# A change to a kernel

A Trainium2 kernel in raw Bass. Each change is traced through the code before it is run; then its result is given, and at the end why.

## The inputs

The reference program's inputs, by name, type and shape:

~~~text
x: float32 [3327, 128]
adj: float32 [3327, 3327]
L0_gnn_gcn_w: float32 [128, 128]
L0_gnn_gcn_b: float32 [128]
L0_gnn_ln_g: float32 [128]
L0_gnn_ln_b: float32 [128]
L0_gnn_w_in: float32 [128, 512]
L0_gnn_conv_w: float32 [256, 4]
L0_gnn_conv_b: float32 [256]
L0_gnn_w_xp: float32 [256, 40]
L0_gnn_w_dt: float32 [8, 256]
L0_gnn_b_dt: float32 [256]
L0_gnn_A_log: float32 [256, 16]
L0_gnn_D_skip: float32 [256]
L0_gnn_w_out: float32 [256, 128]
L1_gnn_W: float32 [128, 128]
L2_gnn_gat_W: float32 [3, 128, 128]
L2_gnn_gat_a: float32 [3, 256, 1]
L2_gnn_edge_Wih: float32 [384, 128]
L2_gnn_edge_Whh: float32 [384, 128]
L2_gnn_edge_bih: float32 [384]
L2_gnn_edge_bhh: float32 [384]
L2_gnn_node_Wih: float32 [384, 128]
L2_gnn_node_Whh: float32 [384, 128]
L2_gnn_node_bih: float32 [384]
L2_gnn_node_bhh: float32 [384]
L3_gnn_W1: float32 [64, 128]
L3_gnn_W2: float32 [64, 64]
L3_gnn_W3: float32 [64, 128]
L3_gnn_U1: float32 [2, 128, 128]
L3_gnn_U2: float32 [2, 128, 128]
L3_gnn_ln_g: float32 [128]
L3_gnn_ln_b: float32 [128]
~~~

## The kernel

This version passes the check below. Parts that the changes do not touch are left out, as marked.

~~~python
# ... lines 1 to 3 stand in the diff
F32 = mybir.dt.float32
BF16 = mybir.dt.bfloat16
I32 = mybir.dt.int32
ACT = mybir.ActivationFunctionType
ALU = mybir.AluOpType
AX = mybir.AxisListType.X
ds = bass.ds
N = 3327
P = 128
T = (N + P - 1) // P
NP = T * P
CW = 416
NCH = NP // CW
PW = 2 * P
NPC = NP // PW
BANK = 512
GROUPS = [(g, min(4, T - 4 * g)) for g in range((T + 3) // 4)]
DI = 256
DS = 16
DR = 8
HEADS = 3
# ... lines 25 to 31 stand in the diff
    def __init__(self, nc, name, ctx):
        self.nc, self.name, self.ctx, self.all, self.block = nc, name, ctx, [], None
    def sb(self, what, shape, dt=F32):
        return self.ctx.enter_context(self.nc.sbuf_tensor(f"{self.name}_{what}", shape, dt))
    def ps(self, what, shape, dt=F32):
        return self.ctx.enter_context(self.nc.psum_tensor(f"{self.name}_{what}", shape, dt))
    def sem(self, what):
        self.all.append(self.nc.alloc_semaphore(name=f"{self.name}_{what}"))
        return self.all[-1]
    def sems(self, what, n):
        return [self.sem(f"{what}{b}") for b in range(n)]
class Counter:
    def __init__(self, eng, sem):
        self.eng, self.sem, self.base, self.n, self.outer = eng, sem, 0, 0, []
    def __call__(self, op):
        op.then_inc(self.sem, 1)
        self.n += 1
        self.eng.wait_ge(self.sem, self.base + self.n)
    @contextmanager
    def loop(self, rounds, per):
        with self.eng.Fori(0, rounds) as i:
            self.outer.append((self.base, self.n))
            self.base, self.n = self.base + self.n + i * per, 0
            yield i
            assert self.n == per, f"a round counts {self.n}, not {per}"
        base, n = self.outer.pop()
        self.base, self.n = base, n + rounds * per
def signal(eng, op, sem, value):
    op.then_inc(sem, 1)
    eng.wait_ge(sem, value + 1)
def opens(eng, *sems):
    for s in sems:
        for one in s if isinstance(s, (list, tuple)) else (s,):
            eng.sem_inc(one, 1)
def apart(eng):
    eng.nop(nofuse=True)
@contextmanager
def stage(nc, name):
    with ExitStack() as ctx:
        st = Stage(nc, name, ctx)
# ... lines 72 to 75 left out
def pairs(eng, count, body):
    with eng.Fori(0, count // 2) as i:
        body(i, 0)
        body(i, 1)
    if count % 2:
        body(count // 2, 0)
def layer_norm(nc, k, name, src, dst, relu, scale=None, shift=None):
    with stage(nc, name) as st:
        mean, var = st.ps("mean", [P, 2, BANK]), st.ps("var", [P, 2, BANK])
        xc, sq, sd, rs = (st.sb(w, [P, 2, CW]) for w in ("xc", "sq", "sd", "rs"))
        s_mean, s_xc, s_sq, s_var, s_sd, s_out = (st.sems(w, 2) for w in ("mean", "xc", "sq", "var", "sd", "out"))
        s_v = st.sem("v")
# ... lines 88 to 90 left out
        def _(pe):
            opens(pe, s_mean, s_var)
            with pe.Fori(0, NCH // 2) as i:
                for b in range(2):
                    pe.wait_ge(s_xc[b], i + 1)
                    pe.matmul(mean[:, b, :CW], k.avg[:], src[:, cols(i, b)], start=True, stop=True).then_inc(s_mean[b], 1)
                for b in range(2):
                    pe.wait_ge(s_sq[b], i + 2)
                    pe.wait_ge(s_sd[b], i + 1)
                    pe.matmul(var[:, b, :CW], k.avg[:], sq[:, b, :], start=True, stop=True).then_inc(s_var[b], 1)
        @st.block.vector
        def _(v):
            opens(v, s_xc, s_out)
            own = Counter(v, s_v)
            per = 2 if relu else 6
# ... lines 106 to 131 left out
def by_tiles(nc, name, emit, place, width=P, scale=None):
    with stage(nc, name) as st:
        ps = st.ps("ps", [P, len(GROUPS), BANK])
        s_full, s_out = st.sems("full", len(GROUPS)), st.sems("out", 2)
        @st.block.tensor
        def _(pe):
            opens(pe, s_full)
            for g, n in GROUPS:
                for q in range(n):
                    op = emit(pe, ps[:, g, q * width:(q + 1) * width], 4 * g + q)
                op.then_inc(s_full[g], 1)
        def copies(eng, who):
            opens(eng, s_out[who])
            count = 0
            for g, n in GROUPS:
                if g % 2 != who:
                    continue
                eng.wait_ge(s_full[g], 2)
# ... lines 150 to 158 left out
            eng.wait_ge(s_out[who], count + 1)
# ... lines 160 to 168 left out
def rows_times(nc, k, name, src, w, dst, scale=None):
    by_tiles(nc, name, lambda pe, out, t: pe.matmul(out, src[:, t * P:(t + 1) * P], w, start=True, stop=True),
             rows_of(dst), scale=scale)
def spread(nc, k, name, vec, dst):
    with stage(nc, name) as st:
        diag = st.sb("diag", [P, T, P])
        ps = st.ps("ps", [P, len(GROUPS), BANK])
        s_diag, s_full, s_out = st.sem("diag"), st.sem("full"), st.sem("out")
        @st.block.vector
        def _(v):
            opens(v, s_diag)
            for t in range(T):
                v.tensor_scalar(diag[:, t, :], k.ident[:], vec[:, t:t + 1], None, ALU.mult).then_inc(s_diag, 1)
        @st.block.tensor
        def _(pe):
            opens(pe, s_full)
            for g, n in GROUPS:
                pe.wait_ge(s_diag, 4 * g + n + 1)
                pe.matmul(ps[:, g, 0:n * P], k.ones[:], diag[:, 4 * g:4 * g + n, :], start=True, stop=True).then_inc(s_full, 1)
        @st.block.scalar
        def _(a):
            opens(a, s_out)
            for g, n in GROUPS:
                a.wait_ge(s_full, g + 2)
                a.activation(rows_of(dst)(g, n), ps[:, g, 0:n * P], ACT.Copy).then_inc(s_out, 1)
            a.wait_ge(s_out, len(GROUPS) + 1)
# ... lines 195 to 201 left out
def vec_columns():
    at, found = 0, {}
    for name, n in VECS:
        found[name] = at
        at += n
    return found, at
VCOL, NVEC = vec_columns()
def setup(nc, k, d):
    with stage(nc, "setup") as st:
# ... lines 211 to 213 left out
        ps = st.ps("ps", [P, 7, BANK])
        small = st.ps("small", [P, 2 * HEADS])
        s_c, s_x, s_w, s_v, s_m = st.sem("const"), st.sem("x"), st.sem("w"), st.sem("vec"), st.sem("m")
        s_t, s_copy, s_wa, s_own, s_a = st.sem("t"), st.sem("copy"), st.sem("wa"), st.sem("own"), st.sem("act")
# ... lines 218 to 220 left out
        def _(sp):
# ... lines 222 to 225 left out
            sp.dma_start(xr[0:N - full * P, full, :], x[full * P:N, :]).then_inc(s_x, 16)
# ... lines 227 to 275 left out
        def _(v):
# ... lines 277 to 287 left out
            for g, n in GROUPS:
                v.wait_ge(s_t, g + 2)
                own(v.tensor_copy(k.XT[:, 4 * g * P:(4 * g + n) * P], ps[:, g, 0:n * P]))
                v.sem_inc(s_copy, 1)
            for g in range((NW + 3) // 4):
                n = min(4, NW - 4 * g)
                v.wait_ge(s_t, 7 + g + 2)
                for q in range(n):
                    j = 4 * g + q
                    rows, width = (DA if j == AT_W2 else P), (DA if j >= AT_W1 else P)
# ... lines 298 to 302 left out
        def _(pe):
# ... lines 304 to 306 left out
            for g, n in GROUPS:
                for q in range(n):
                    op = pe.transpose(ps[:, g, q * P:(q + 1) * P], xr[:, 4 * g + q, :], k.ident[:])
                op.then_inc(s_t, 1)
            pe.wait_ge(s_w, 16 * (len(WEIGHTS) + 4) + 1)
            for g in range((NW + 3) // 4):
                pe.wait_ge(s_copy, g + 2)
                for q in range(min(4, NW - 4 * g)):
                    j = 4 * g + q
                    rows, width = (DA if j >= AT_W1 else P), (DA if j == AT_W2 else P)
                    op = pe.transpose(ps[0:width, g, q * P:q * P + rows], wr[0:rows, j, 0:width], k.ident[0:rows, 0:rows])
                op.then_inc(s_t, 1)
# ... lines 319 to 322 left out
def adjacency_and_gcn(nc, k, adj, adjT):
    with stage(nc, "gcn") as st:
        row = st.sb("row", [P, 2, NP])
        AT = st.sb("AT", [P, 2, T, PW])
        junk = st.sb("junk", [P, NP], BF16)
        pick = st.sb("pick", [P, P])
        ps, acc = st.ps("ps", [P, 7, BANK]), st.ps("acc", [P, 2, PW])
        s_pad, s_own = st.sem("pad"), st.sem("own")
        s_row, s_deg, s_min = st.sems("row", 2), st.sems("deg", 2), st.sems("min", 2)
        s_tr, s_ev = st.sems("tr", 7), st.sems("ev", 7)
        s_acc, s_agg, s_diag, s_store = st.sems("acc", 2), st.sems("agg", 2), st.sems("diag", 2), st.sems("store", 2)
        @st.block.sync
        def _(sp):
            opens(sp, s_row)
            sp.wait_ge(s_pad, 2)
            def body(i, b):
                c = 2 * i + b
                for r in range(2):
                    sp.wait_ge(s_tr[6], 2 * c + r + 1)
# ... lines 342 to 345 left out
                    if isinstance(c, int) and c == NPC - 1 and r == 1:
                        n = N - (T - 1) * P
                        sp.dma_start(row[0:n, r, 0:N], adj[(T - 1) * P:N, :]).then_inc(s_row[r], 16)
                    else:
                        sp.dma_start(row[:, r, 0:N], adj[ds((2 * c + r) * P, P), :]).then_inc(s_row[r], 16)
            pairs(sp, NPC, body)
        @st.block.gpsimd
        def _(g):
            opens(g, s_pad)
            g.memset(row[:, :, N:NP], 0.0).then_inc(s_pad, 1)
        @st.block.tensor
        def _(pe):
            opens(pe, s_tr, s_acc)
            def body(i, b):
                c = 2 * i + b
                for r in range(2):
                    pe.wait_ge(s_row[r], 16 * (c + 1) + 1)
                    for g, n in GROUPS:
                        pe.wait_ge(s_ev[g], 2 * c + r + 1)
# ... lines 365 to 384 left out
        def _(v):
            opens(v, s_min, s_diag, s_ev[0::2])
            own = Counter(v, s_own)
            def body(i, b):
# ... lines 389 to 395 left out
                for r in range(2):
                    block = AT[:, b, ds(2 * c + r, 1), r * P:(r + 1) * P].rearrange("p o w -> p (o w)")
                    own(v.scalar_tensor_tensor(pick[:], block, 1.0, k.ident[:], ALU.mult, ALU.mult,
                                               accum_out=k.dn[:, ds(2 * c + r, 1)]))
# ... lines 400 to 405 left out
        def _(a):
            opens(a, s_deg, s_agg, s_store, s_ev[1::2])
            def body(i, b):
# ... lines 409 to 416 left out
                signal(a, a.activation(k.OT[:, ds(c * PW, PW)], acc[:, b, :], ACT.Relu,
                                       bias=k.vec[:, VCOL["L0_gnn_gcn_b"]:VCOL["L0_gnn_gcn_b"] + 1]), s_agg[b], i + 1)
# ... lines 419 to 423 left out
def inspect_adjacency(nc, k):
    with stage(nc, "inspect") as st:
        root, low, rowlow = st.sb("root", [P, T]), st.sb("low", [P, 1]), st.sb("rowlow", [1, 1])
        ps = st.ps("ps", [1, P])
        s_deg, s_root, s_low, s_t, s_own = st.sem("deg"), st.sem("root"), st.sem("low"), st.sem("t"), st.sem("own")
# ... lines 429 to 441 left out
        def _(a):
            opens(a, s_root)
            a.wait_ge(s_deg, 2)
            signal(a, a.activation(root[:], k.deg[:], ACT.Sqrt), s_root, 1)
        @st.block.tensor
        def _(pe):
            opens(pe, s_t)
            pe.wait_ge(s_low, 2)
            pe.transpose(ps[:], low[:], k.ident[:]).then_inc(s_t, 1)
def mamba_inputs(nc, k):
    with stage(nc, "min") as st:
# ... lines 453 to 460 left out
        s_own, s_act = st.sem("own"), st.sem("act")
# ... lines 462 to 545 left out
def mamba_scan(nc, k):
    with stage(nc, "scan") as st:
        dA, dB, H = (st.sb(w, [P, 2, 2, CW]) for w in ("dA", "dB", "H"))
        last = st.sb("last", [P, DS, 2])
# ... lines 550 to 553 left out
        s_bb, s_cc, s_dA, s_scan, s_dB, s_hc, s_y = (st.sems(w, 2) for w in ("bb", "cc", "dA", "scan", "dB", "hc", "y"))
        s_yz, s_wo, s_xt, s_own = st.sem("yz"), st.sem("wo"), st.sem("xt"), st.sem("own")
# ... lines 556 to 558 left out
        def _(pe):
            opens(pe, s_bb, s_cc, s_y, s_wo)
            with pe.Fori(0, NCH) as i:
# ... lines 562 to 569 left out
                for n in range(DS):
# ... lines 571 to 577 left out
                    op.then_inc(s_y[n % 2], 1)
# ... lines 579 to 584 left out
        def _(a):
            opens(a, s_dA)
            with a.Fori(0, NCH) as i:
                cols = ds(i * CW, CW)
                for n in range(DS):
                    b, u = n % 2, i * HALF + n // 2
                    a.wait_ge(s_scan[b], u + 1)
                    apart(a)
                    a.activation(dA[:, b, 0, :], k.DT[:, 0, cols], ACT.Exp, scale=k.alog[:, 0, n:n + 1]).then_inc(s_dA[b], 1)
                    a.activation(dA[:, b, 1, :], k.DT[:, 1, cols], ACT.Exp, scale=k.alog[:, 1, n:n + 1]).then_inc(s_dA[b], 1)
        @st.block.vector
        def _(v):
# ... lines 597 to 599 left out
            with own.loop(NCH, 2 * DS + 2) as i:
                cols = ds(i * CW, CW)
                for n in range(DS):
# ... lines 603 to 610 left out
                    v.wait_ge(s_y[b], u + 1)
                    signal(v, v.tensor_tensor(HC[:, b], H[:, b], cc[:, b:b + 1, :CW].to_broadcast([P, 2, CW]), ALU.mult), s_hc[b], u + 1)
                for b in range(2):
                    v.wait_ge(s_y[b], (i + 1) * HALF + 1)
# ... lines 615 to 620 left out
def adjacency_pass(nc, k, name, adjT, finish, per, signs=None):
    with stage(nc, name) as st:
        AT = st.sb("AT", [P, 2, T, PW])
        acc = st.ps("acc", [P, 2, BANK])
        if signs:
            mask = st.sb("mask", [P, 2, T, PW], BF16)
            sacc = st.ps("sacc", [18, 2, BANK])
            s_mask, s_sacc, s_sout = st.sems("mask", 2), st.sems("sacc", 2), st.sems("sout", 2)
        s_load, s_clear, s_acc, s_out = st.sems("load", 2), st.sems("clear", 2), st.sems("acc", 2), st.sems("out", 2)
        s_own = st.sem("own")
        @st.block.sync
        def _(sp):
            opens(sp, s_load)
            def body(i, b):
                sp.wait_ge(s_acc[b], i + 1)
                if signs:
                    apart(sp)
                    sp.wait_ge(s_mask[0], 2 * i + b + 1)
                    sp.wait_ge(s_mask[1], 2 * i + b + 1)
                sp.dma_start(AT[:, b], adjT[ds(2 * i + b, 1)].rearrange("o p t w -> p (o t) w")).then_inc(s_load[b], 16)
            pairs(sp, NPC, body)
        @st.block.tensor
        def _(pe):
            opens(pe, s_acc, *([s_sacc] if signs else []))
            def body(i, b):
# ... lines 646 to 653 left out
                op.then_inc(s_acc[b], 1)
# ... lines 655 to 663 left out
        def _(v):
            opens(v, s_clear, s_out, *([s_mask] if signs else []))
            own = Counter(v, s_own)
            def body(i, b):
# ... lines 668 to 676 left out
                v.wait_ge(s_acc[b], i + 2)
# ... lines 678 to 685 left out
        if signs:
            @st.block.scalar
            def _(a):
                opens(a, s_sout)
                def body(i, b):
                    c = 2 * i + b
                    for s in range(2):
                        a.wait_ge(s_sacc[s], c + 2)
                        signal(a, a.activation(signs[s][:, ds(c * PW, PW)], sacc[:, s, :PW], ACT.Copy), s_sout[s], c + 1)
                pairs(a, NPC, body)
def gru(nc, k, name, sup, w, bi, bh, weight):
    with stage(nc, name) as st:
        ps = st.ps("ps", [P, 2, 4, BANK])
        rg, zg, nt, ng, o = (st.sb(x, [P, 2, CW]) for x in ("r", "z", "nt", "ng", "o"))
        s_ps, s_rz, s_nt, s_n, s_out = (st.sems(x, 2) for x in ("ps", "rz", "nt", "n", "out"))
        s_own = st.sem("own")
# ... lines 702 to 745 left out
def split_gat_vectors(nc, k, V):
    with stage(nc, "split") as st:
        rest = st.sb("rest", [P, T, 6])
        s_own = st.sem("own")
        @st.block.vector
        def _(v):
            own = Counter(v, s_own)
            for part in range(3):
                own(v.tensor_copy(k.V3[:, :, 6 * part:6 * part + 6], V[:]))
                own(v.tensor_tensor(rest[:], V[:], k.V3[:, :, 6 * part:6 * part + 6], ALU.subtract))
                own(v.tensor_copy(V[:], rest[:]))
def attention_logits(nc, k, h, Gp, Gm, E):
    with stage(nc, f"elog{h}") as st:
        ps = st.ps("ps", [P, 2, 2, BANK])
        s_ps, s_out = st.sems("ps", 2), st.sems("out", 2)
        @st.block.tensor
        def _(pe):
            opens(pe, s_ps)
            with pe.Fori(0, NCH // 2) as i:
                for b in range(2):
                    cols = ds((2 * i + b) * CW, CW)
                    pe.wait_ge(s_out[b], 2 * i + 1)
                    for s, (x, y) in enumerate(((Gp, Gm), (Gm, Gp))):
                        pe.matmul(ps[:, b, s, :CW], k.gsel[:, 2 * h, :], x[:, cols], start=True, stop=False)
                        op = pe.matmul(ps[:, b, s, :CW], k.gsel[:, 2 * h + 1, :], y[:, cols], start=False, stop=True)
                    op.then_inc(s_ps[b], 1)
        @st.block.vector
        def _(v):
            opens(v, s_out)
            own = Counter(v, st.sem("own"))
            with own.loop(NCH // 2, 4) as i:
                for b in range(2):
                    cols = ds((2 * i + b) * CW, CW)
                    v.wait_ge(s_ps[b], i + 2)
                    for s in range(2):
                        own(v.tensor_scalar(E[:, s, cols], ps[:, b, s, :CW], 0.2, None, ALU.mult))
                        signal(v, v.tensor_tensor(E[:, s, cols], E[:, s, cols], ps[:, b, s, :CW], ALU.max), s_out[b], 2 * i + s + 1)
def attention_head(nc, k, h, adj, E, SUP):
    with stage(nc, f"head{h}") as st:
# ... lines 785 to 787 left out
        ps, acc = st.ps("ps", [P, 7, BANK]), st.ps("acc", [P, P])
        s_pad, s_own = st.sem("pad"), st.sem("own")
        s_row, s_L, s_P, s_PA = (st.sems(w, 2) for w in ("row", "L", "P", "PA"))
        s_tr, s_ev = st.sems("tr", 7), st.sem("ev")
        s_acc, s_sup = st.sem("acc"), st.sem("sup")
        HT2 = T // 2
        @st.block.gpsimd
        def _(g):
            opens(g, s_pad)
            g.memset(row[:, :, N:NP], 0.0).then_inc(s_pad, 1)
        @st.block.sync
        def _(sp):
            opens(sp, s_row)
            sp.wait_ge(s_pad, 2)
            def body(i):
                for b in range(2):
                    sp.wait_ge(s_PA[b], i + 1)
                    if isinstance(i, int) and b == 1:
                        n = N - (T - 1) * P
                        sp.dma_start(row[0:n, b, 0:N], adj[(T - 1) * P:N, :]).then_inc(s_row[b], 16)
                    else:
                        sp.dma_start(row[:, b, 0:N], adj[ds((2 * i + b) * P, P), :]).then_inc(s_row[b], 16)
            with sp.Fori(0, HT2 - 1) as i:
                body(i)
            body(HT2 - 1)
        @st.block.vector
        def _(v):
# ... lines 815 to 817 left out
            with own.loop(HT2, 8) as i:
                for b in range(2):
# ... lines 820 to 824 left out
                    v.wait_ge(s_tr[6], 2 * i + 1)
# ... lines 826 to 839 left out
                for b in range(2):
# ... lines 841 to 843 left out
                    v.wait_ge(s_acc, 2 * i + b + 2)
# ... lines 845 to 851 left out
        def _(a):
            opens(a, s_P, s_ev)
            with a.Fori(0, HT2) as i:
                def exps(b):
                    a.wait_ge(s_L[b], i + 2)
                    signal(a, a.activation(L[:, b, :], L[:, b, :], ACT.Exp, bias=ml[:, b:b + 1], accum_out=rs[:, b, 0:1]), s_P[b], i + 1)
                exps(0)
                exps(1)
                for b in range(2):
                    a.wait_ge(s_acc, 2 * i + b + 1)
                    for g, n in GROUPS:
                        a.wait_ge(s_tr[g], 2 * i + b + 2)
                        signal(a, a.activation(PT[:, 4 * g:4 * g + n, :], ps[:, g, 0:n * P].rearrange("p (t w) -> p t w", w=P), ACT.Copy),
                               s_ev, (2 * i + b) * 7 + g + 1)
        @st.block.tensor
        def _(pe):
            opens(pe, s_tr, s_acc)
            with pe.Fori(0, HT2) as i:
                for b in range(2):
                    pe.wait_ge(s_PA[b], i + 2)
                    pe.wait_ge(s_ev, (2 * i + b) * 7 + 1)
                    for g, n in GROUPS:
                        for q in range(n):
                            j = 4 * g + q
                            op = pe.transpose(ps[:, g, q * P:(q + 1) * P], L[:, b, j * P:(j + 1) * P], k.ident[:])
                        op.then_inc(s_tr[g], 1)
                    pe.wait_ge(s_sup, 2 * i + b + 1)
                    pe.wait_ge(s_ev, (2 * i + b + 1) * 7 + 1)
                    for j in range(T):
                        op = pe.matmul(acc[:], k.SW[:, j, :], PT[:, j, :], start=j == 0, stop=j == T - 1)
                    op.then_inc(s_acc, 1)
def queries_and_keys(nc, k, name, src, QT, KT):
    with stage(nc, name) as st:
        ps = st.ps("ps", [P, 3, BANK])
        q1 = st.sb("q1", [DA, CW])
        s_a, s_q1, s_q, s_copy = st.sem("a"), st.sem("q1"), st.sem("q"), st.sem("copy")
        @st.block.tensor
        def _(pe):
            opens(pe, s_a, s_q)
            with pe.Fori(0, NCH) as i:
                cols = ds(i * CW, CW)
                pe.wait_ge(s_copy, 2 * i + 1)
                pe.matmul(ps[0:DA, 0, :CW], k.wt[:, AT_W1, 0:DA], src[:, cols], start=True, stop=True)
                pe.matmul(ps[0:DA, 1, :CW], k.wt[:, AT_W3, 0:DA], src[:, cols], start=True, stop=True).then_inc(s_a, 1)
                pe.wait_ge(s_q1, i + 2)
                apart(pe)
                pe.matmul(ps[0:DA, 2, :CW], k.wt[0:DA, AT_W2, 0:DA], q1[:], start=True, stop=True).then_inc(s_q, 1)
        @st.block.scalar
        def _(a):
            opens(a, s_q1, s_copy)
            with a.Fori(0, NCH) as i:
                cols = ds(i * CW, CW)
                a.wait_ge(s_a, i + 2)
                signal(a, a.activation(q1[:], ps[0:DA, 0, :CW], ACT.Copy), s_q1, i + 1)
                signal(a, a.activation(KT[:, cols], ps[0:DA, 1, :CW], ACT.Copy), s_copy, 2 * i + 1)
# ... lines 907 to 1003 stand in the diff
        s_ps, s_out = st.sems("ps", 2), st.sems("out", 2)
        @st.block.tensor
        def _(pe):
            opens(pe, s_ps)
            with pe.Fori(0, NCH // 2) as i:
                for b in range(2):
                    pe.wait_ge(s_out[b], i + 1)
                    for n, (w, x) in enumerate(terms):
                        op = pe.matmul(ps[:, b, :CW], w, x[:, ds((2 * i + b) * CW, CW)], start=n == 0, stop=n == len(terms) - 1)
                    op.then_inc(s_ps[b], 1)
        @st.block.vector
        def _(v):
            opens(v, s_out)
            with v.Fori(0, NCH // 2) as i:
                for b in range(2):
                    cols = ds((2 * i + b) * CW, CW)
                    v.wait_ge(s_ps[b], i + 2)
                    signal(v, v.tensor_tensor(Z[:, cols], first[:, cols], ps[:, b, :CW], ALU.add), s_out[b], i + 1)
def program(nc, d, out, probes=()):
    adjT = nc.dram_tensor("adjT", (NPC, P, T, PW), F32).ap()
    probes = dict(probes)
    def probe(name, buf):
        if name in probes:
            with stage(nc, "probe_" + name) as st:
                s = st.sem("s")
                @st.block.sync
                def _(sp):
                    opens(sp, s)
                    sp.dma_start(probes[name], buf[:]).then_inc(s, 16)
                    sp.wait_ge(s, 17)
    with ExitStack() as ctx:
        def sb(name, shape, dt=F32):
            return ctx.enter_context(nc.sbuf_tensor(name, shape, dt))
        k = Kept()
        k.XT, k.HT, k.OT = sb("XT", [P, NP]), sb("HT", [P, NP]), sb("OT", [P, NP])
        k.ident, k.nident, k.avg, k.ones = (sb(n, [P, P]) for n in ("ident", "nident", "avg", "ones"))
        k.eps, k.vec, k.wt, k.gatw = sb("eps", [P, 1]), sb("vec", [P, NVEC]), sb("wt", [P, NW, P]), sb("gatw", [P, HEADS, P])
        k.wa, k.gsel = sb("wa", [P, 2 * HEADS]), sb("gsel", [18, 6, P])
        k.deg, k.rdeg, k.dinv, k.dn, k.least = (sb(n, [P, T]) for n in ("deg", "rdeg", "dinv", "dn", "least"))
        k.negative = sb("negative", [1, 1], I32)
        with ExitStack() as early:
# ... lines 1045 to 1052 left out
            with nc.sbuf_tensor("SW0", [P, T, P], F32) as k.SW:
# ... lines 1054 to 1068 left out
        with nc.sbuf_tensor("DB", [P, NP], F32) as DB:
# ... lines 1070 to 1076 left out
        with nc.sbuf_tensor("Gp", [18, NP], F32) as Gp, nc.sbuf_tensor("Gm", [18, NP], F32) as Gm:
            with nc.sbuf_tensor("V", [P, T, 6], F32) as V, nc.sbuf_tensor("V3", [P, T, 18], BF16) as k.V3:
# ... lines 1079 to 1084 left out
            with nc.sbuf_tensor("DNB", [P, NP], F32) as DNB:
                spread(nc, k, "spread2", k.dn, DNB)
                gru(nc, k, "gru1", k.OT, AT_EDGE, VCOL["L2_gnn_edge_bih"], VCOL["L2_gnn_edge_bhh"], DNB)
            with nc.sbuf_tensor("E2", [P, 2, NP], F32) as E2:
# ... lines 1089 to 1092 left out
        with nc.sbuf_tensor("DNB2", [P, NP], F32) as DNB:
# ... lines 1094 to 1099 left out
        with nc.sbuf_tensor("ZT", [P, NP], F32) as ZT, nc.sbuf_tensor("Xa", [P, T, P], F32) as Xa:
            src = k.HT
            for n in range(2):
                with nc.sbuf_tensor(f"QT{n}", [DA, NP], F32) as QT, nc.sbuf_tensor(f"KT{n}", [DA, NP], F32) as KT:
# ... lines 1104 to 1109 left out
                with nc.sbuf_tensor(f"RB{n}", [P, NP], F32) as RB:
# ... lines 1111 to 1113 left out
                if n == 0:
                    to_rows(nc, k, "xfrows", k.OT, k.SW)
                    with nc.sbuf_tensor("XaT", [P, NP], F32) as XaT:
# ... lines 1117 to 1119 left out
                else:
                    with nc.sbuf_tensor("XbT", [P, NP], F32) as XbT:
# ... lines 1122 to 1126 left out
def copy_all(nc, k, name, src, dst, scale=1.0):
    with stage(nc, name) as st:
        s = st.sem("s")
# ... lines 1130 to 1132 left out
def finish(nc, k, out):
    with stage(nc, "add") as st:
        s = st.sem("s")
        st.block.vector(lambda v: (opens(v, s), signal(v, v.tensor_tensor(k.XT[:], k.XT[:], k.HT[:], ALU.add), s, 1)))
    to_rows(nc, k, "outrows", k.XT, k.SW)
    with stage(nc, "store") as st:
        s = st.sem("s")
        full = N // P
        @st.block.sync
        def _(sp):
            opens(sp, s)
            sp.dma_start(out[0:full * P, :].rearrange("(t p) d -> p t d", p=P), k.SW[:, 0:full, :]).then_inc(s, 16)
            sp.dma_start(out[full * P:N, :], k.SW[0:N - full * P, full, :]).then_inc(s, 16)
            sp.wait_ge(s, 33)
# ... lines 1147 to 1165 left out
~~~

## The check

Each version is built for the chip and then run in the instruction-level simulator with its race detector on. The run must end, and the outputs must be finite and agree with the reference within bounds. A version can fail by a data race, a semaphore race, a deadlock, NaN or inf, wrong values, a read of memory that it has not written, or a refusal by the build. The simulator fills memory that was never written with NaN and refuses most reads of bytes that still belong to an earlier tile.

## Change 1, to the kernel above

~~~diff
--- before.py
+++ after.py
@@ -1,3 +1,4 @@
+import math
 from contextlib import ExitStack, contextmanager
 import concourse.bass as bass
 from concourse import mybir
@@ -25,7 +26,6 @@
 DA = 64
 MASKED = -9e15
 TOP_P = 0.9
-SEARCH = 24
 class Kept:
     pass
 class Stage:
@@ -907,97 +907,275 @@
                 a.wait_ge(s_q, i + 2)
                 signal(a, a.activation(QT[:, cols], ps[0:DA, 2, :CW], ACT.Copy), s_copy, 2 * i + 2)
 def top_p_attention(nc, k, name, QT, KT, X, Y):
-    LOWEST = -10.43
-    WIDTH = 10.5
+    LOWEST, HIGHEST = -10.43, 0.07
+    ROUNDS, BISECTIONS = 6, 40
+    Q = T // 2
+    E = W = None
     with stage(nc, name) as st:
-        Z, E = st.sb("Z", [P, 2, NP]), st.sb("E", [P, 2, NP])
+        E, W = st.sb("E", [P, 2, 2, NP]), k.OT
         PT, qs, junk = st.sb("PT", [P, T, P]), st.sb("qs", [DA, 2, P]), st.sb("junk", [P, NP], BF16)
-        mx, nmx, S, lo, cand, mass, step, goal, rm, ge = (
-            st.sb(w, [P, 2]) for w in ("mx", "nmx", "S", "lo", "cand", "mass", "step", "goal", "rm", "ge"))
-        lg, ps, acc = st.ps("lg", [P, 4, BANK]), st.ps("ps", [P, 3, BANK]), st.ps("acc", [P, P])
-        s_q, s_lg, s_z, s_max, s_E, s_A = (st.sems(w, n) for w, n in (("q", 2), ("lg", 4), ("z", 4), ("max", 2), ("E", 2), ("A", 2)))
-        s_tr, s_ev, s_acc, s_y, s_own = st.sem("tr"), st.sem("ev"), st.sem("acc"), st.sem("y"), st.sem("own")
-        H2 = T // 2
-        @st.block.tensor
-        def _(pe):
-            opens(pe, s_lg, s_tr, s_acc)
-            with pe.Fori(0, H2) as i:
-                for b in range(2):
-                    pe.wait_ge(s_q[b], i + 2)
+        part = st.sb("part", [P, 2, 2, NCH])
+        mx, nmx, mu, S, lnS, goal, rS, r4, rm = (st.sb(w, [P, 2, 2]) for w in ("mx", "nmx", "mu", "S", "lnS", "goal", "rS", "r4", "rm"))
+        t, d = st.sb("t", [P, 2, 2]), st.sb("d", [P, 2, 2])
+        F, f, gain, mid, away, far, width, hit, dd, dt, s2, sg = (
+            st.sb(w, [P, 2]) for w in ("F", "f", "gain", "mid", "away", "far", "width", "hit", "dd", "dt", "s2", "sg"))
+        bracket, side = st.sb("bracket", [P, 2, 2]), st.sb("side", [P, 2, 2], I32)
+        e, half, tau, extra = st.sb("e", [P, 2]), st.sb("half", [P, 2]), st.sb("tau", [P, 2]), st.sb("extra", [P, 2])
+        below, above, thr, open_ = (st.sb(w, [P, 2]) for w in ("below", "above", "thr", "open"))
+        top, cum, keep = st.sb("top", [P, 2, 8]), st.sb("cum", [P, 2, 8]), st.sb("keep", [P, 2, 8])
+        one8, count, some = st.sb("one8", [P, 8]), st.sb("count", [1, 1]), st.sb("some", [1, 1], I32)
+        lg, ps, acc, flag = st.ps("lg", [P, 3, BANK]), st.ps("ps", [P, 3, BANK]), st.ps("acc", [P, P]), st.ps("flag", [1, 2])
+        s_q, s_lg, s_z, s_max, s_E, s_lnS, s_A, s_tr, s_ev, s_acc, s_y = (
+            st.sem(w) for w in ("q", "lg", "z", "max", "E", "lnS", "A", "tr", "ev", "acc", "y"))
+        s_t, s_tau, s_extra, s_s2, s_sg, s_open, s_flag, s_own, s_pool, s_rare = (
+            st.sem(w) for w in ("t", "tau", "extra", "s2", "sg", "open", "flag", "own", "pool", "rare"))
+        def over_pairs(eng, body, own=None, per=0):
+            body(0, 0)
+            with (own.loop(Q // 2 - 1, 2 * per) if own else eng.Fori(0, Q // 2 - 1)) as i:
+                body(2 * i + 1, 1)
+                body(2 * i + 2, 0)
+            body(Q - 2, (Q - 2) % 2)
+            body(Q - 1, (Q - 1) % 2)
+        def is_last(p):
+            return isinstance(p, int) and p == Q - 1
+        def is_first(p):
+            return isinstance(p, int) and p == 0
+        @st.block.tensor
+        def _(pe):
+            opens(pe, s_lg, s_tr, s_acc, s_flag)
+            def logits(p):
+                for q in range(2):
+                    pe.wait_ge(s_q, 2 * p + q + 2)
                     for j in range(NCH):
-                        m = j % 4
-                        pe.wait_ge(s_z[m], 2 * (2 * i + b) + j // 4 + 1)
-                        pe.matmul(lg[:, m, :CW], qs[:, b, :], KT[:, j * CW:(j + 1) * CW], start=True, stop=True).then_inc(s_lg[m], 1)
-                for b in range(2):
-                    u = 2 * i + b
-                    pe.wait_ge(s_A[b], i + 2)
+                        n = NCH * (2 * p + q) + j
+                        pe.wait_ge(s_z, max(n - 2, 0) + 1 if isinstance(n, int) else n - 1)
+                        pe.matmul(lg[:, j % 3, :CW], qs[:, q, :], KT[:, j * CW:(j + 1) * CW], start=True, stop=True).then_inc(s_lg, 1)
+            def products(p, b):
+                for q in range(2):
+                    u = 2 * p + q
+                    pe.wait_ge(s_A, u + 2)
                     for g, n in GROUPS:
                         pe.wait_ge(s_ev, 7 * u + max(0, g - 2) + 1)
-                        for q in range(n):
-                            j = 4 * g + q
-                            op = pe.transpose(ps[:, g % 3, q * P:(q + 1) * P], E[:, b, j * P:(j + 1) * P], k.ident[:])
+                        for r in range(n):
+                            j = 4 * g + r
+                            op = pe.transpose(ps[:, g % 3, r * P:(r + 1) * P], E[:, b, q, j * P:(j + 1) * P], k.ident[:])
                         op.then_inc(s_tr, 1)
                     pe.wait_ge(s_y, u + 1)
                     pe.wait_ge(s_ev, 7 * (u + 1) + 1)
                     for j in range(T):
                         op = pe.matmul(acc[:], PT[:, j, :], X[:, j, :], start=j == 0, stop=j == T - 1)
                     op.then_inc(s_acc, 1)
+            def body(p, b):
+                if not is_first(p):
+                    products(p - 1, 1 - b)
+                if not is_last(p):
+                    logits(p + 1)
+                pe.wait_ge(s_open, p + 2)
+                apart(pe)
+                pe.matmul(flag[:], k.ones[:, 0:1], open_[:], start=True, stop=True).then_inc(s_flag, 1)
+            logits(0)
+            over_pairs(pe, body)
+            products(Q - 1, (Q - 1) % 2)
         @st.block.scalar
         def _(a):
-            opens(a, s_q, s_z, s_E, s_ev, s_y)
-            with a.Fori(0, H2) as i:
-                for b in range(2):
-                    u = 2 * i + b
-                    a.wait_ge(s_lg[3], 4 * i + 1)
-                    signal(a, a.activation(qs[:, b, :], QT[:, ds(u * P, P)], ACT.Copy), s_q[b], i + 1)
-                    a.wait_ge(s_A[b], i + 1)
+            opens(a, s_q, s_z, s_E, s_lnS, s_ev, s_y)
+            def exponentials(p, b):
+                for q in range(2):
+                    u = 2 * p + q
+                    a.wait_ge(s_lg, (NCH * (u - 1) if not isinstance(u, int) or u > 1 else 0) + 1)
+                    signal(a, a.activation(qs[:, q, :], QT[:, ds(u * P, P)], ACT.Copy), s_q, u + 1)
+                if not isinstance(p, int) or p > 1:
+                    a.wait_ge(s_tr, 14 * (p - 1) + 1)
+                for q in range(2):
+                    u = 2 * p + q
                     for j in range(NCH):
-                        m = j % 4
-                        a.wait_ge(s_lg[m], 2 * u + j // 4 + 2)
-                        signal(a, a.activation(Z[:, b, j * CW:(j + 1) * CW], lg[:, m, :CW], ACT.Copy), s_z[m], 2 * u + j // 4 + 1)
-                    a.wait_ge(s_max[b], i + 2)
-                    a.wait_ge(s_tr, 14 * i + 1)
-                    signal(a, a.activation(E[:, b, 0:N], Z[:, b, 0:N], ACT.Exp, bias=nmx[:, b:b + 1], accum_out=S[:, b:b + 1]), s_E[b], i + 1)
-                for b in range(2):
-                    u = 2 * i + b
+                        a.wait_ge(s_lg, NCH * u + j + 2)
+                        n = min(CW, N - j * CW)
+                        signal(a, a.activation(E[:, b, q, j * CW:j * CW + n], lg[:, j % 3, :n], ACT.Copy,
+                                               accum_out=part[:, b, q, j:j + 1]), s_z, NCH * u + j + 1)
+                for q in range(2):
+                    a.wait_ge(s_max, 2 * p + q + 2)
+                    signal(a, a.activation(E[:, b, q, 0:N], E[:, b, q, 0:N], ACT.Exp, bias=nmx[:, b, q:q + 1],
+                                           accum_out=S[:, b, q:q + 1]), s_E, 2 * p + q + 1)
+                signal(a, a.activation(lnS[:, b, :], S[:, b, :], ACT.Ln), s_lnS, p + 1)
+            def results(p, b):
+                for q in range(2):
+                    u = 2 * p + q
                     a.wait_ge(s_acc, u + 1)
                     for g, n in GROUPS:
                         a.wait_ge(s_tr, 7 * u + g + 2)
                         signal(a, a.activation(PT[:, 4 * g:4 * g + n, :], ps[:, g % 3, 0:n * P].rearrange("p (t w) -> p t w", w=P), ACT.Copy),
                                s_ev, 7 * u + g + 1)
                     a.wait_ge(s_acc, u + 2)
-                    signal(a, a.activation(Y[:, ds(u, 1), :].rearrange("p o w -> p (o w)"), acc[:], ACT.Copy, scale=rm[:, b:b + 1]), s_y, u + 1)
+                    signal(a, a.activation(Y[:, ds(u, 1), :].rearrange("p o w -> p (o w)"), acc[:], ACT.Copy, scale=rm[:, b, q:q + 1]), s_y, u + 1)
+            def body(p, b):
+                if not is_first(p):
+                    results(p - 1, 1 - b)
+                if not is_last(p):
+                    exponentials(p + 1, 1 - b)
+            exponentials(0, 0)
+            over_pairs(a, body)
+            results(Q - 1, (Q - 1) % 2)
+        @st.block.gpsimd
+        def _(g):
+            opens(g, s_tau, s_extra, s_sg)
+            own = Counter(g, s_pool)
+            own(g.memset(e[:], 2.718281828459045))
+            own(g.memset(half[:], 0.5))
+            def spread_of(p):
+                g.wait_ge(s_s2, p + 2)
+                signal(g, g.tensor_tensor(sg[:], s2[:], half[:], ALU.pow), s_sg, p + 1)
+            def body(p, b):
+                for r in range(ROUNDS + 1):
+                    n = (ROUNDS + 1) * p + r + 1
+                    g.wait_ge(s_t, n + 1)
+                    apart(g)
+                    x = t[:, r % 2, :] if r < ROUNDS else bracket[:, 1, :]
+                    signal(g, g.tensor_tensor(tau[:], e[:], x, ALU.pow), s_tau, n)
+                    if r < ROUNDS - 1:
+                        if r:
+                            own(g.tensor_tensor(dt[:], t[:, r % 2, :], t[:, 1 - r % 2, :], ALU.subtract))
+                        signal(g, g.tensor_tensor(extra[:], tau[:], r4[:, b, :], ALU.mult), s_extra, (ROUNDS - 1) * p + r + 1)
+                if not is_last(p):
+                    spread_of(p + 1)
+            spread_of(0)
+            over_pairs(g, body, own, ROUNDS - 2)
         @st.block.vector
         def _(v):
-            opens(v, s_max, s_A)
+            opens(v, s_max, s_A, s_t, s_s2, s_open)
             own = Counter(v, s_own)
-            own(v.memset(E[:, :, N:NP], 0.0))
-            with own.loop(H2, 2 + 3 + 7 * SEARCH + 4) as i:
-                for b in range(2):
-                    for m in range(4):
-                        v.wait_ge(s_z[m], 2 * (2 * i + b) + 3)
-                    own(v.tensor_reduce(mx[:, b:b + 1], Z[:, b, 0:N], AX, ALU.max))
-                    signal(v, v.tensor_scalar(nmx[:, b:b + 1], mx[:, b:b + 1], -1.0, None, ALU.mult), s_max[b], i + 1)
-                for b in range(2):
-                    v.wait_ge(s_E[b], i + 2)
-                own(v.tensor_scalar(goal[:], S[:], TOP_P, None, ALU.mult))
-                own(v.tensor_scalar(lo[:], mx[:], LOWEST, None, ALU.add))
-                own(v.memset(step[:], WIDTH / 2))
+            own(v.memset(E[:, :, :, N:NP], 0.0))
+            own(v.memset(W[:, N:NP], 0.0))
+            own(v.memset(one8[:], 1.0))
+            def maxima(p, b):
+                for q in range(2):
+                    v.wait_ge(s_z, NCH * (2 * p + q + 1) + 1)
+                    own(v.tensor_reduce(mx[:, b, q:q + 1], E[:, b, q, 0:N], AX, ALU.max))
+                    signal(v, v.tensor_scalar(nmx[:, b, q:q + 1], mx[:, b, q:q + 1], -1.0, None, ALU.mult), s_max, 2 * p + q + 1)
+                own(v.tensor_reduce(mu[:, b, :], part[:, b], AX, ALU.add))
+                own(v.scalar_tensor_tensor(mu[:, b, :], mu[:, b, :], 1.0 / N, nmx[:, b, :], ALU.mult, ALU.add))
+            def first_guess(p, b):
+                v.wait_ge(s_E, 2 * p + 3)
+                v.wait_ge(s_lnS, p + 2)
+                own(v.reciprocal(rS[:, b, :], S[:, b, :]))
+                own(v.tensor_scalar(r4[:, b, :], rS[:, b, :], 4.0, None, ALU.mult))
+                own(v.tensor_scalar(goal[:, b, :], S[:, b, :], TOP_P, None, ALU.mult))
+                own(v.tensor_tensor(s2[:], lnS[:, b, :], mu[:, b, :], ALU.subtract))
+                signal(v, v.tensor_scalar(s2[:], s2[:], -math.log(N), 0.005, ALU.add, ALU.max), s_s2, p + 1)
+                own(v.scalar_tensor_tensor(f[:], s2[:], 2.0, mu[:, b, :], ALU.mult, ALU.add))
+                own(v.memset(bracket[:, 0, :], LOWEST))
+                own(v.memset(bracket[:, 1, :], HIGHEST))
+                v.wait_ge(s_sg, p + 2)
+                own(v.tensor_scalar(gain[:], sg[:], math.sqrt(2) / 0.1755, None, ALU.mult))
+                own(v.scalar_tensor_tensor(f[:], sg[:], -1.28 * math.sqrt(2), f[:], ALU.mult, ALU.add))
+                signal(v, v.tensor_scalar(t[:, 0, :], f[:], -10.2, -0.01, ALU.max, ALU.min), s_t, (ROUNDS + 1) * p + 1)
+            def search_round(p, b, r):
+                n = (ROUNDS + 1) * p + r + 1
+                now, last = r % 2, 1 - r % 2
+                v.wait_ge(s_tau, n + 1)
+                for q in range(2):
+                    own(v.scalar_tensor_tensor(junk[:, 0:N], E[:, b, q, 0:N], tau[:, q:q + 1], E[:, b, q, 0:N],
+                                               ALU.is_ge, ALU.mult, accum_out=F[:, q:q + 1]))
+                own(v.tensor_tensor(f[:], F[:], rS[:, b, :], ALU.mult))
+                own(v.tensor_scalar(side[:, 0, :], f[:], TOP_P, None, ALU.is_ge))
+                own(v.tensor_scalar(side[:, 1, :], f[:], TOP_P, None, ALU.is_lt))
+                for end in range(2):
+                    op = v.copy_predicated(bracket[:, end, :], side[:, end, :], t[:, now, :])
+                    if r < ROUNDS - 1 or end == 0:
+                        own(op)
+                    else:
+                        signal(v, op, s_t, n + 1)
+                if r == ROUNDS - 1:
+                    return
+                v.wait_ge(s_extra, (ROUNDS - 1) * p + r + 2)
+                own(v.scalar_tensor_tensor(d[:, now, :], extra[:], -TOP_P, f[:], ALU.add, ALU.add))
+                if r:
+                    own(v.tensor_tensor(dd[:], d[:, now, :], d[:, last, :], ALU.subtract))
+                    own(v.scalar_tensor_tensor(dd[:], dd[:], -1.0, dd[:], ALU.mult, ALU.max))
+                    own(v.tensor_scalar(dd[:], dd[:], 1e-9, None, ALU.max))
+                    own(v.reciprocal(dd[:], dd[:]))
+                    own(v.scalar_tensor_tensor(far[:], dt[:], -1.0, dt[:], ALU.mult, ALU.max))
+                    own(v.tensor_tensor(far[:], far[:], dd[:], ALU.mult))
+                    own(v.scalar_tensor_tensor(far[:], gain[:], 1.0 / 3.0, far[:], ALU.mult, ALU.max))
+                    own(v.scalar_tensor_tensor(gain[:], gain[:], 3.0, far[:], ALU.mult, ALU.min))
+                own(v.tensor_tensor(far[:], d[:, now, :], gain[:], ALU.mult))
+                own(v.tensor_tensor(far[:], far[:], t[:, now, :], ALU.add))
+                own(v.tensor_tensor(mid[:], bracket[:, 0, :], bracket[:, 1, :], ALU.add))
+                own(v.tensor_tensor(width[:], bracket[:, 1, :], bracket[:, 0, :], ALU.subtract))
+                own(v.scalar_tensor_tensor(mid[:], mid[:], 0.5, far[:], ALU.mult, ALU.subtract))
+                own(v.scalar_tensor_tensor(away[:], mid[:], -1.0, mid[:], ALU.mult, ALU.max))
+                own(v.scalar_tensor_tensor(hit[:], away[:], 2.0, width[:], ALU.mult, ALU.is_ge))
+                own(v.tensor_tensor(mid[:], mid[:], hit[:], ALU.mult))
+                signal(v, v.tensor_tensor(t[:, last, :], far[:], mid[:], ALU.add), s_t, n + 1)
+            def bisect(b):
+                n = 0
+                v.sem_clear(s_rare)
+                for op in (lambda: v.memset(thr[:], 0.0), lambda: v.memset(width[:], 0.5)):
+                    op().then_inc(s_rare, 1)
+                v.wait_ge(s_rare, 2)
+                with v.Fori(0, BISECTIONS):
+                    v.sem_clear(s_rare)
+                    v.tensor_tensor(tau[:], thr[:], width[:], ALU.add).then_inc(s_rare, 1)
+                    v.wait_ge(s_rare, 1)
+                    for q in range(2):
+                        v.scalar_tensor_tensor(junk[:, 0:N], E[:, b, q, 0:N], tau[:, q:q + 1], E[:, b, q, 0:N],
+                                               ALU.is_ge, ALU.mult, accum_out=F[:, q:q + 1]).then_inc(s_rare, 1)
+                        v.wait_ge(s_rare, 2 + q)
+                    v.tensor_tensor(hit[:], F[:], goal[:, b, :], ALU.is_ge).then_inc(s_rare, 1)
+                    v.wait_ge(s_rare, 4)
+                    v.tensor_tensor(hit[:], hit[:], width[:], ALU.mult).then_inc(s_rare, 1)
+                    v.wait_ge(s_rare, 5)
+                    v.tensor_tensor(thr[:], thr[:], hit[:], ALU.add).then_inc(s_rare, 1)
+                    v.wait_ge(s_rare, 6)
+                    v.tensor_scalar(width[:], width[:], 0.5, None, ALU.mult).then_inc(s_rare, 1)
+                    v.wait_ge(s_rare, 7)
+            def threshold(p, b):
+                v.wait_ge(s_tau, (ROUNDS + 1) * (p + 1) + 1)
+                for q in range(2):
+                    own(v.scalar_tensor_tensor(W[:, 0:N], E[:, b, q, 0:N], tau[:, q:q + 1], E[:, b, q, 0:N],
+                                               ALU.is_lt, ALU.mult, accum_out=below[:, q:q + 1]))
+                    own(v.max(top[:, q, :], W[:]))
+                own(v.tensor_tensor(above[:], S[:, b, :], below[:], ALU.subtract))
+                for q in range(2):
+                    own(v.tensor_tensor_scan(cum[:, q, :], one8[:], top[:, q, :], above[:, q:q + 1], ALU.mult, ALU.add))
+                own(v.tensor_tensor(open_[:], cum[:, :, 7], goal[:, b, :], ALU.is_lt))
+                own(v.tensor_tensor(hit[:], above[:], goal[:, b, :], ALU.is_ge))
+                signal(v, v.tensor_tensor(open_[:], open_[:], hit[:], ALU.add), s_open, p + 1)
+                own(v.tensor_tensor(cum[:], cum[:], top[:], ALU.subtract))
+                for q in range(2):
+                    own(v.tensor_scalar(keep[:, q, :], cum[:, q, :], goal[:, b, q:q + 1], 2.0, ALU.is_ge, ALU.mult))
+                own(v.tensor_tensor(keep[:], keep[:], top[:], ALU.add))
+                own(v.tensor_reduce(thr[:], keep[:], AX, ALU.min))
+                v.wait_ge(s_flag, p + 2)
                 apart(v)
-                with own.loop(SEARCH, 7):
-                    own(v.tensor_tensor(cand[:], lo[:], step[:], ALU.add))
-                    for b in range(2):
-                        own(v.scalar_tensor_tensor(junk[:, 0:N], Z[:, b, 0:N], cand[:, b:b + 1], E[:, b, 0:N],
-                                                   ALU.is_ge, ALU.mult, accum_out=mass[:, b:b + 1]))
-                    own(v.tensor_tensor(ge[:], mass[:], goal[:], ALU.is_ge))
-                    own(v.tensor_tensor(ge[:], ge[:], step[:], ALU.mult))
-                    own(v.tensor_tensor(lo[:], lo[:], ge[:], ALU.add))
-                    own(v.tensor_scalar(step[:], step[:], 0.5, None, ALU.mult))
-                for b in range(2):
-                    own(v.scalar_tensor_tensor(E[:, b, 0:N], Z[:, b, 0:N], lo[:, b:b + 1], E[:, b, 0:N],
-                                               ALU.is_ge, ALU.mult, accum_out=mass[:, b:b + 1]))
-                    own(v.tensor_scalar(mass[:, b:b + 1], mass[:, b:b + 1], 1e-12, None, ALU.max))
-                    signal(v, v.reciprocal(rm[:, b:b + 1], mass[:, b:b + 1]), s_A[b], i + 1)
+                own(v.tensor_reduce(count[:], flag[:], AX, ALU.add))
+                own(v.tensor_scalar(some[:], count[:], 0.5, None, ALU.is_ge))
+                found = v.value_load(some[0:1, 0:1])
+                with v.If(found != 0):
+                    bisect(b)
+                for q in range(2):
+                    own(v.scalar_tensor_tensor(E[:, b, q, 0:N], E[:, b, q, 0:N], thr[:, q:q + 1], E[:, b, q, 0:N],
+                                               ALU.is_ge, ALU.mult, accum_out=F[:, q:q + 1]))
+                    own(v.tensor_scalar(F[:, q:q + 1], F[:, q:q + 1], 1e-12, None, ALU.max))
+                    signal(v, v.reciprocal(rm[:, b, q:q + 1], F[:, q:q + 1]), s_A, 2 * p + q + 1)
+            def body(p, b):
+                for r in range(ROUNDS):
+                    search_round(p, b, r)
+                    if r == 3 and not is_last(p):
+                        maxima(p + 1, 1 - b)
+                threshold(p, b)
+                if not is_last(p):
+                    first_guess(p + 1, 1 - b)
+            maxima(0, 0)
+            first_guess(0, 0)
+            start = own.n
+            body(0, 0)
+            per = own.n - start
+            with own.loop(Q // 2 - 1, 2 * per) as i:
+                body(2 * i + 1, 1)
+                body(2 * i + 2, 0)
+            body(Q - 2, (Q - 2) % 2)
+            body(Q - 1, (Q - 1) % 2)
 def add_products(nc, k, name, terms, Z, first):
     with stage(nc, name) as st:
         ps = st.ps("ps", [P, 2, BANK])
~~~

### Trace

**1. Hunks in order.** Constants used: N=3327, T=26, NP=3328, CW=416, NCH=8, Q=13, seven GROUPS.
- Imports: `math` is added and `SEARCH` is dropped.
- Buffers: `Z` goes. `E` becomes [P,2,2,NP], `W` is `k.OT`, and many small tiles are new. `lg` shrinks from 4 banks to 3, and `flag` [1,2] in PSUM is new.
- Semaphores: per-slot lists (`s_lg`, `s_z`, `s_q`, ...) become single counters. `s_t`, `s_tau`, `s_extra`, `s_s2`, `s_sg`, `s_open`, `s_flag`, `s_pool`, `s_rare` are among the new ones.
- PE: `logits`, `products`, and a flag matmul.
- Scalar: `exponentials`, `results`.
- GpSimd: pow for `sg` and `tau`; also `dt` and `extra`.
- Vector: maxima, first guess, six search rounds, threshold, an optional bisection, normalisation.

**2. Space and iteration.** Old `Z`+`E` took 2·2·3328·4 = 53,248 bytes per partition, and the new `E` takes the same. The small tiles add little. `over_pairs` runs p=0, then five rounds covering 1..10, then 11 (slot 1) and 12 (slot 0). Slots alternate as p%2, so all 13 pairs are visited once.

**3. Do GpSimd and Vector hand over `t`, `tau` and `extra` correctly?** `first_guess(p)` signals `s_t` with value 7p+1, making it 7p+2. GpSimd at r=0 has n=7p+1 and waits for n+1=7p+2. Rounds 0..5 each signal once more, giving seven signals per pair. The seventh tau reads `bracket[:, 1, :]`, and `threshold` waits for `s_tau` 7(p+1)+1. Vector completes its `tau` reads through `own` before the next `s_t`. `dt` precedes `extra` on GpSimd, and its `own` wait completes it; Vector reads it after the `s_extra` wait. For r=5 neither is produced or read. The four `dt` operations per body match `ROUNDS - 2`. This handover closes.

**4. Can Vector's own counter drift in the loop or in the `If`?** `per = own.n - start` measures one non-last body, with `maxima(p+1)` and `first_guess(p+1)` included. The loop bodies are all non-last, so 2·per holds. `bisect` counts on `s_rare` only, so the branch cannot change the `own` count. Each `sem_clear` follows a wait that has collected every increment issued before it.

**5. Is `E` overwritten too early?** `exponentials(p')` waits for `s_tr` 14(p'-1)+1 when p'>1. Seven groups for each of two rows give 14 increments per pair, so all transposes of pairs 0..p'-2 have finished. Pair p'-2 is the previous user of the slot. Pads `E[..., N:NP]` are written by Vector's memset. Scalar's last chunk covers min(416, 415)=415 columns and stays off them. That closes.

**6. Is `qs` overwritten too early?** For u=2 Scalar waits for `s_lg` 8·1+1=9. With the opening 1, that means all eight matmuls of row 0 are done, and row 0 used `qs[:, 0, :]`. For u=0 and 1 the two slots are fresh. Both copies precede the logits copies, so PE's `s_q` waits for both rows of pair 0 can be met early.

**7. Does the three-slot `lg` ring protect each slot?** The PE lines are:
`n = NCH * (2 * p + q) + j`
`pe.wait_ge(s_z, max(n - 2, 0) + 1 if isinstance(n, int) else n - 1)`
`pe.matmul(lg[:, j % 3, :CW], ...)`
`s_z` opens at 1, and Scalar's copy of chunk m raises it to m+2. A wait for n-1 therefore establishes that chunks 0..n-3 have been copied. That suits a ring indexed by n%3, but the slot is `j % 3`, and j restarts at 0 for every row of eight chunks.

Row 0 uses slots 0,1,2,0,1,2,0,1, and row 1 starts again at 0,1,2.
- n=3 (j=3, slot 0): the previous user is chunk 0. The wait is 2, so chunk 0 has been copied. Safe.
- n=7 (j=7, slot 1): the previous user is chunk 4. The wait is 6, so chunks 0..4 have been copied. Safe.
- n=8 (q=1, j=0, slot 0): the previous user is chunk 6. The wait is max(6,0)+1=7, so only chunks 0..5 have been copied. Chunk 6 is not covered.
- n=9 (j=1, slot 1): the previous user is chunk 7. The wait is 8, so only chunks 0..6 have been copied. Chunk 7 is not covered.
- n=10 (j=2, slot 2): the previous user is chunk 5, which has been copied.

**8. Does another wait cover chunk 8?** The only other wait before it is `pe.wait_ge(s_q, 2 * p + q + 2)`, here 3. Scalar raises `s_q` to 3 after the two `qs` copies, before any logits copy, so it closes nothing. Scalar reads chunk 6 by `E[:, b, q, ...] <- lg[:, j % 3, :n]` after `s_lg` reaches 8, which means only that chunk 6's matmul has finished. The copy of chunk 5 raises `s_z` to 7. That releases PE to write chunk 8 into bank 0 of `lg` while Scalar goes on to read chunk 6 from the same bank. Nothing orders the two. The Trainium skill says of PSUM that a TensorE write and a ScalarE read of one bank and quadrant at once is a collision, and the bytes here are the same as well.

**9. A middle and a last trip.** In the loop with p=5 inside `logits`, q=0 gives n=80 at j=0: the wait is 79, so chunks through 77 have been copied, while slot 0 was last used by chunk 78. Pair 12, q=1 gives n=200: the wait is 199, so chunks through 197 are covered, while chunk 198 is the previous user. At q=0 the interleaved products may delay PE and hide the overlap. The q=1 boundary follows the q=0 chunks directly and has no such delay.

**10. Remaining places.** `flag`: PE writes after `s_open` p+2, Vector reads after `s_flag` p+2, and the next `s_open` follows that read, so its own bytes are ordered. Whether `flag` shares a bank with `acc` is not shown. Whether `k.OT` is still live at the call is in left-out lines. The Trainium skill does not say whether pow runs on GpSimd in this form. `rm` and `S` are rewritten only after Scalar's later `s_E` signals or Vector's own later maxima, so they close.

**11. Weighing.** The ring indexed by j with a wait counted by n is unprotected at every row boundary, first at chunk 8 of the first pair. It is met before any product, flag read or output. The overlap needs no unusual schedule, since one increment of `s_z` releases the write while the conflicting read is next on Scalar. A build refusal over an unshown operand rule is the main alternative. The forecast is a data race on `lg`, bank 0, between PE's matmul of chunk 8 and Scalar's copy of chunk 6.

Verdict before the run: it fails with a data race (chance of passing: 4 in 100).

### Result

The version failed with a data race.

~~~text
PsumBankConflict: PSUM bank conflict (core 0): Activation READ(topp0_lg) and the earlier PE WRITE(topp0_lg) both use PSUM bank 0, partitions 0-31, and nothing orders them: the earlier instruction is PE instruction #7617 and engine Activation is only synchronized with PE instructions through #7615.
Prior Instruction I-7271 :  PE Matmult wait:S[topp0_z]>=7 out=[dt.float32@topp0_lg_set:[[1536, 128], [1, 416]]] in=[dt.float32@KT0_set:[[3328, 64], [1, 416]], dt.float32@topp0_qs_set+128:[[256, 64], [1, 128]]] start_tensor_calc=True stop_tensor_calc=True tile_size=(64, 128) tile_position=(0, 0)  update:S[topp0_lg]++1
Current Instruction I-8259 : ACT Activation wait:S[topp0_lg]>=8 out=[dt.float32@topp0_E_set+2496:[[13312, 128], [1, 416]], dt.float32@topp0_part_set+6:[[32, 128], [1, 1]]] in=[dt.float32@topp0_lg_set:[[1536, 128], [1, 416]], 0, 1, 0] func=ActivationFunctionType.Copy  update:S[topp0_z]++1
~~~

## Trying a fix

Step 7 found this: I-7271 (`topp0_z`>=7, `qs`+128) is chunk 8; I-8259 (`topp0_lg`>=8, `part`+6) reads chunk 6 in bank 0. A repair must wait one copy later for `j` below 2; `j % 3` keeps static bank addresses. `ps` at `g % 3` already waits out each row.

~~~diff
--- before.py
+++ after.py
@@ -949,5 +949,6 @@
                     for j in range(NCH):
                         n = NCH * (2 * p + q) + j
-                        pe.wait_ge(s_z, max(n - 2, 0) + 1 if isinstance(n, int) else n - 1)
+                        late = 1 if j < 2 else 2
+                        pe.wait_ge(s_z, max(n - late, 0) + 1 if isinstance(n, int) else n + 1 - late)
                         pe.matmul(lg[:, j % 3, :CW], qs[:, q, :], KT[:, j * CW:(j + 1) * CW], start=True, stop=True).then_inc(s_lg, 1)
             def products(p, b):
~~~

At `j` 0 and 1 the wait becomes n, so chunk n-2, the bank's previous user, is copied; `j` 2 needs n-5 and later ones n-3, both covered by n-1. Chunks 0 and 1 still wait for 1, and no copy awaits a later matmul, so no deadlock follows. Remaining risks lie in parts not yet reached: whether `flag` shares a bank with `acc`, `k.OT` as scratch, pow on GpSimd, and the conditional bisection. Chance of passing: 66 in 100.

The patched version passed the check.

The run passed, so the ordering now satisfies the race detector; the patched version was not run on a chip. The patch cures the fault: the write waits for its bank's last reader. Between pairs the later wait adds no order, since `s_q` already follows those copies. So "must wait one copy later for `j` below 2" is too strict: with `j % 3` kept, only `q` = 1 needs the later wait, and a slot taken by `n % 3` would be safe with the old wait. Inside a pair chunk 8 waits for chunk 6, although the bank of chunk 5 may already be free.

## Why change 1 failed

The rule comes from the code: unless another wait already covers it, the wait of a ring that one engine writes and another reads must cover the last reader of the very slot that is written. Before the change, slot and wait both followed `m = j % 4`, with a semaphore `s_z[m]` per slot, and `NCH` = 8 is a multiple of 4. A chip would be harmed: chunk 6's logits can be overwritten unread, and where the write and the read meet in the bank at one time, they raise `PSUM_COLLISION` by the Trainium skill's PSUM page.

The trace in hindsight. Step 7 decided it, and step 8 named the exact pair of accesses. Step 11 is false in "unprotected at every row boundary", and step 9 in "At q=0 the interleaved products may delay PE and hide the overlap". At p=5, q=0 PE waits for `s_q` 12, reached by the `qs` copy of u=10. Scalar issues that copy only after `exponentials(4)`, whose `signal` waits for every logits copy, so chunks 78 and 79 are already copied. Only the 13 boundaries inside pairs are open, not all 25. The patched version settles, for build and simulator only, step 10's doubts on the `flag` bank, `k.OT` and pow on GpSimd.

To carry over. For each write into a ring that another engine reads, find the last reader of that slot and check that a wait covers it. Look above all where slot and wait follow different counts and an inner loop's length is not a multiple of the ring size. At each boundary, also list other waits that may already cover the slot's last reader.
